# A change to a kernel

A Trainium2 kernel in Tile for eight cores. Each change is traced through the code before it is run; then its result is given, and at the end why.

## The inputs

From the reference program:

~~~python
kernel_name = 'mk_rec_standalone_d1_rec_r8_c9d8d2'
_drawn_inputs = setup_float32
def setup_float32(seed: int=0):
    np.random.seed(seed)
    _w = jnp.asarray
    def _rec_inputs():
        import jax
        import jax.numpy as jnp
        _rk = jax.random.key(0)
        r_x = -0.0002422 + 0.999987 * jax.random.normal(jax.random.fold_in(_rk, 1), (2048, 50, 32), jnp.float32)
        return r_x
    r_x = _rec_inputs()
    def _L0_rec_setup():
        import jax, jax.numpy as jnp
        import numpy as np
        B, N, D, T, HOPS = (2048, 50, 32, 2, 1)
        key = jax.random.key(0)
        ks = jax.random.split(key, 12)
        s = 0.05
        return {'x': jax.random.normal(ks[0], (B, N, D), jnp.float32), 'masker_param': jax.random.normal(ks[1], (T, N * D, N * N), jnp.float32) * s, 'masker_bias': jax.random.normal(ks[2], (T, N * N), jnp.float32) * s, 'weight': jax.random.normal(ks[3], (HOPS, D, D), jnp.float32) * s, 'w_ih': jax.random.normal(ks[4], (3 * D, D), jnp.float32) * s, 'w_hh': jax.random.normal(ks[5], (3 * D, D), jnp.float32) * s, 'b_ih': jax.random.normal(ks[6], (3 * D,), jnp.float32) * s, 'b_hh': jax.random.normal(ks[7], (3 * D,), jnp.float32) * s, 'bn_gamma': jnp.ones((T * N * D,), jnp.float32), 'bn_beta': jnp.zeros((T * N * D,), jnp.float32), 'ln_gamma': jnp.ones((T, N, D), jnp.float32), 'ln_beta': jnp.zeros((T, N, D), jnp.float32), 'attn_w': jax.random.normal(ks[8], (1, D), jnp.float32) * s, 'attn_b': jax.random.normal(ks[9], (1,), jnp.float32) * s}
    _L0_rec_all = _L0_rec_setup()
    _L0_rec_in = {k: v for k, v in _L0_rec_all.items() if k in ('masker_param', 'masker_bias', 'weight', 'w_ih', 'w_hh', 'b_ih', 'b_hh', 'bn_gamma', 'bn_beta', 'ln_gamma', 'ln_beta', 'attn_w', 'attn_b')}
    del _L0_rec_all
    return {'r_x': r_x, 'L0_rec_masker_param': _L0_rec_in['masker_param'], 'L0_rec_masker_bias': _L0_rec_in['masker_bias'], 'L0_rec_weight': _L0_rec_in['weight'], 'L0_rec_w_ih': _L0_rec_in['w_ih'], 'L0_rec_w_hh': _L0_rec_in['w_hh'], 'L0_rec_b_ih': _L0_rec_in['b_ih'], 'L0_rec_b_hh': _L0_rec_in['b_hh'], 'L0_rec_bn_gamma': _L0_rec_in['bn_gamma'], 'L0_rec_bn_beta': _L0_rec_in['bn_beta'], 'L0_rec_ln_gamma': _L0_rec_in['ln_gamma'], 'L0_rec_ln_beta': _L0_rec_in['ln_beta'], 'L0_rec_attn_w': _L0_rec_in['attn_w'], 'L0_rec_attn_b': _L0_rec_in['attn_b']}
def setup_float32(seed=0):
    import zlib
    import numpy as np
    out = dict(_drawn_inputs(seed))
    spreads = {'L0_rec_bn_gamma': (1.0, 0.2),
     'L0_rec_bn_beta': (0.0, 0.1),
     'L0_rec_ln_gamma': (1.0, 0.2),
     'L0_rec_ln_beta': (0.0, 0.1)}
    factors = {'L0_rec_masker_param': 4.958,
     'L0_rec_masker_bias': 8.0,
     'L0_rec_b_ih': 5.531,
     'L0_rec_b_hh': 5.806}
    for name, (base, spread) in spreads.items():
        noise = np.random.default_rng([zlib.crc32(name.encode()), seed]).standard_normal(out[name].shape)
        drawn = base * np.exp(spread * noise) if base else spread * noise
        out[name] = jnp.asarray(drawn.astype(out[name].dtype))
    for name, factor in factors.items():
        out[name] = (out[name] * factor).astype(out[name].dtype)
    return out
def setup_inputs():
    return {k: jnp.asarray(v).astype(jnp.bfloat16) for k, v in setup_float32(0).items()}
~~~

## The kernel

This version passes the check below.

~~~python
import numpy as np
import concourse.bass as bass
import concourse.tile as tile
from concourse import mybir
from concourse.masks import make_identity
F32 = mybir.dt.float32
BF = mybir.dt.bfloat16
AF = mybir.ActivationFunctionType
OP = mybir.AluOpType
AX = mybir.AxisListType
ET = mybir.EngineType
def input_shard_spec():
    return {"r_x": (("core_a", "core_b", "hbm"), None, None)}
def bcast(ap, axis, n):
    a = ap.unsqueeze(axis)
    shape = list(a.shape)
    shape[axis] = n
    return a.to_broadcast(shape)
def kernel(tc, ins, outs):
    nc = tc.nc
    with (
        tc.sbuf_pool(name="const", bufs=1) as cp,
        tc.sbuf_pool(name="wpool", bufs=3) as wpool,
        tc.sbuf_pool(name="work", bufs=3) as wk,
        tc.sbuf_pool(name="big", bufs=1) as bg,
        tc.psum_pool(name="psum", bufs=8) as pp,
        tc.manual_schedule(engines={ET.PE, ET.Pool, ET.Activation, ET.DVE}),
    ):
        body(nc, tc, ins, outs, cp, wpool, wk, bg, pp)
def body(nc, tc, ins, outs, cp, wpool, wk, bg, pp):
    out = outs[0]
    x = ins["r_x"]
    wp = ins["L0_rec_masker_param"]
    wb = ins["L0_rec_masker_bias"]
    NB, N, D, T = 256, 50, 32, 2
    ND = N * D
    NP = 25
    NL = 50
    GRP = [list(range(8))]
    PH = [(0, 20), (20, 40), (40, 50)]
    Y = bg.tile([128, 2, 2, 32, 50], BF, name="Y")
    Yf = Y[:].rearrange("p t h d n -> p (t h d n)")
    x_sb = Yf[:, 3200:6400].rearrange("p (h e) -> p h e", h=2)
    xr3 = x.rearrange("(p h) n d -> h p (n d)", h=2)
    nc.sync.dma_start(out=x_sb[:, 0, :], in_=xr3[0])
    wtiles = {}
    def load_w(Q, split=False):
        L0, L1 = 4 * Q, min(4 * Q + 4, NL)
        w = wpool.tile([128, 13, 400], BF, name="w")
        for t in range(T):
            a, b = max(L0, NP * t), min(L1, NP * t + NP)
            if a >= b:
                continue
            o = slice(100 * (a - L0), 100 * (b - L0))
            s = wp[t, :, 100 * (a - NP * t) : 100 * (b - NP * t)]
            nc.sync.dma_start(out=w[:, 0:6, o], in_=s[0:768, :].rearrange("(k p) f -> p k f", p=128))
            nc.sync.dma_start(out=w[:, 6:12, o], in_=s[768:1536, :].rearrange("(k p) f -> p k f", p=128))
            if split:
                nc.sync.dma_start(out=x_sb[:, 1, :], in_=xr3[1])
            nc.sync.dma_start(out=w[0:64, 12, o], in_=s[1536:1600, :])
            nc.sync.dma_start(
                out=w[64:65, 12, o], in_=wb[t : t + 1, 100 * (a - NP * t) : 100 * (b - NP * t)]
            )
        wtiles[Q] = w
    load_w(0, split=True)
    load_w(1)
    load_w(2)
    ident = cp.tile([128, 128], BF, name="ident")
    make_identity(nc, ident[:])
    wsm = cp.tile([96, 3, D], BF, name="wsm")
    nc.vector.memset(wsm[:], 0.0)
    nc.gpsimd.dma_start(out=wsm[0:96, 0, :], in_=ins["L0_rec_w_ih"][:, :])
    nc.gpsimd.dma_start(out=wsm[0:96, 1, :], in_=ins["L0_rec_w_hh"][:, :])
    nc.gpsimd.dma_start(out=wsm[0:32, 2, :], in_=ins["L0_rec_weight"][0, :, :])
    bb = cp.tile([3, 2, D], BF, name="bb")
    nc.gpsimd.dma_start(out=bb[:, 0, :], in_=ins["L0_rec_b_ih"].rearrange("(g d) -> g d", g=3))
    nc.gpsimd.dma_start(out=bb[:, 1, :], in_=ins["L0_rec_b_hh"].rearrange("(g d) -> g d", g=3))
    awr = cp.tile([1, 33], BF, name="awr")
    nc.gpsimd.dma_start(out=awr[:, 0:32], in_=ins["L0_rec_attn_w"][:, :])
    nc.gpsimd.dma_start(out=awr[:, 32:33], in_=ins["L0_rec_attn_b"].rearrange("(o d) -> o d", o=1))
    h_sb = bg.tile([128, NL, 128], BF, name="h_sb")
    nat = h_sb[0:50, 0:4, :].rearrange("p v (h e) -> p v h e", h=2)
    nc.gpsimd.dma_start(
        out=nat[:, 0, 0, :], in_=ins["L0_rec_bn_gamma"].rearrange("(l e) -> l e", e=64)
    )
    nc.gpsimd.dma_start(
        out=nat[:, 1, 0, :], in_=ins["L0_rec_bn_beta"].rearrange("(l e) -> l e", e=64)
    )
    lnp = [ins["L0_rec_ln_gamma"], ins["L0_rec_ln_beta"]]
    for k in range(2):
        nc.gpsimd.dma_start(
            out=nat[:, 2 + k, 0, :], in_=lnp[k].rearrange("t (p r) d -> (t p) (r d)", r=2)
        )
    xblk = bg.tile([128, 128, 2, 64], BF, name="xblk")
    xbz = xblk[:].rearrange("p b s e -> p (b s e)").bitcast(F32)
    nc.gpsimd.memset(xbz[:, 0:4096], 0.0)
    zero = cp.tile([128, 1], F32, name="zero")
    nc.vector.memset(zero[:], 0.0)
    nc.scalar.copy(xbz[:, 4096:8192].unsqueeze(1), bcast(zero[:], 2, 4096))
    CL = cp.tile([100, 2, 2, 2, 32], BF, name="CL")
    nc.vector.memset(CL[:], 0.0)
    onh = cp.tile([100, 2], BF, name="onh")
    xn = x.rearrange("(p h) n d -> h n p d", h=2)
    def load_xb(h, r):
        with nc.allow_non_contiguous_dma(reason="64 B rows of x"):
            nc.sync.dma_start(
                out=xblk[64 * r : 64 * r + 50, :, 1 - h, 32 * r : 32 * r + 32], in_=xn[h]
            )
    def load_cl():
        for k in range(2):
            for h in range(2):
                nc.sync.dma_start(
                    out=CL[50 * h : 50 * h + 50, :, h, k, :], in_=lnp[k].rearrange("t n d -> n t d")
                )
    load_xb(0, 0)
    adjb = []
    for s in range(3):
        a = bg.tile([128, 2, 8, 64], BF, name=f"adj{s}")
        nc.vector.memset(a[:, :, :, 50:64], 0.0)
        adjb.append(a)
    xT = bg.tile([128, 13, 2, 128], BF, name="xT")
    nc.vector.memset(xT[64:128, 12, :, :], 0.0)
    nc.vector.memset(xT[64:65, 12, :, :], 1.0)
    def x_trans(h):
        for g in range(0, 13, 4):
            n = min(4, 13 - g)
            pt = pp.tile([128, 8, 128], BF, name="ps")
            for s in range(n):
                kt = g + s
                w = 128 if kt < 12 else 64
                nc.tensor.transpose(pt[0:w, s, :], x_sb[:, h, kt * 128 : kt * 128 + w], ident[:])
            if g == 12:
                nc.vector.tensor_copy(xT[0:64, 12, h, :], pt[0:64, 0, :])
            else:
                nc.vector.tensor_copy(xT[:, g : g + n, h, :], pt[:, 0:n, :])
    def warm(n):
        pt = pp.tile([128, 8, 128], BF, name="ps")
        for s in range(n):
            nc.tensor.transpose(pt[:, s % 8, :], ident[:], ident[:])
    warm(22)
    x_trans(0)
    warm(18)
    adjT = bg.tile([128, NL, 2, 128], BF, name="adjT")
    GA = [bg.tile([128, NL, 128], BF, name=f"GA{i}") for i in range(2)]
    xG = bg.tile([128, 28, 128], BF, name="xG")
    def main(Q, h, mid=None):
        npr = min(4, NL - 4 * Q)
        nn, nw = 2 * npr, 100 * npr
        w = wtiles[Q]
        ps = pp.tile([128, 512], F32, name="ps")
        for kt in range(13):
            K = 128 if kt < 12 else 65
            nc.tensor.matmul(
                ps[:, 0:nw], lhsT=xT[0:K, kt, h, :], rhs=w[0:K, kt, 0:nw],
                start=(kt == 0), stop=(kt == 12),
            )
            if kt == 6 and mid is not None:
                mid()
        a = adjb[Q % 3]
        nc.scalar.activation(
            a[:, h, 0:nn, 0:50], ps[:, 0:nw].rearrange("p (n m) -> p n m", m=50), AF.Relu
        )
    def norm(Q, split=False):
        npr = min(4, NL - 4 * Q)
        nn = 2 * npr
        a = adjb[Q % 3]
        rs = wk.tile([128, 2, 8], F32, name="rs")
        for hs in ([slice(0, 1), slice(1, 2)] if split else [slice(0, 2)]):
            nc.vector.tensor_reduce(out=rs[:, hs, 0:nn], in_=a[:, hs, 0:nn, 0:50], axis=AX.X, op=OP.add)
            nc.vector.tensor_scalar(rs[:, hs, 0:nn], rs[:, hs, 0:nn], 1e-6, None, op0=OP.add)
            nc.vector.reciprocal(rs[:, hs, 0:nn], rs[:, hs, 0:nn])
            for h in range(hs.start, hs.stop):
                eng = nc.gpsimd if (not split and True) else nc.vector
                eng.tensor_tensor(
                    a[:, h, 0:nn, 0:50], a[:, h, 0:nn, 0:50], bcast(rs[:, h, 0:nn], 2, 50), op=OP.mult
                )
    def trans(Q):
        npr = min(4, NL - 4 * Q)
        a = adjb[Q % 3]
        pt = pp.tile([128, 8, 128], BF, name="ps")
        for s in range(npr):
            for h in range(2):
                nc.tensor.transpose(
                    pt[:, 2 * s + h, :], a[:, h, 2 * s : 2 * s + 2, :].rearrange("p a m -> p (a m)"),
                    ident[:],
                )
        nc.vector.tensor_copy(
            adjT[:, 4 * Q : 4 * Q + npr].rearrange("p l h b -> p (l h) b"), pt[:, 0 : 2 * npr, :]
        )
    def agg(ph, b0, nb):
        L0, L1 = PH[ph]
        n2 = 2 * (L1 - L0)
        ps = pp.tile([128, 512], F32, name="ps")
        for i in range(nb):
            nc.tensor.matmul(
                ps[:, i * n2 : i * n2 + n2],
                lhsT=xblk[:, b0 + i].rearrange("p s e -> p (s e)"),
                rhs=adjT[:, L0:L1, :, b0 + i], start=True, stop=True,
            )
        pv = ps[:, 0 : nb * n2].rearrange("p (b l h) -> p l h b", b=nb, h=2)
        nc.vector.tensor_copy(GA[1][0:64, L0:L1, b0 : b0 + nb], pv[0:64, :, 1, :])
        nc.scalar.copy(GA[0][64:128, L0:L1, b0 : b0 + nb], pv[64:128, :, 0, :])
    stt = [cp.tile([128, 2, b - a], F32, name=f"stt{i}") for i, (a, b) in enumerate(PH)]
    gst = {}
    bst = [cp.tile([128, b - a, 6], F32, name=f"bst{i}") for i, (a, b) in enumerate(PH)]
    def ginfo(Q):
        L0 = 4 * Q
        npr = min(4, NL - L0)
        ph = [i for i, (a, b) in enumerate(PH) if a <= L0 < b][0]
        p0 = L0 if L0 < 25 else L0 - 25
        return L0, L0 + npr, npr, npr * 128, ph, L0 - PH[ph][0], p0
    def gA(Q):
        L0, L1, npr, e, ph, lo, p0 = ginfo(Q)
        pg = [pp.tile([128, 512], F32, name="ps") for _ in range(3)]
        for g in (0, 2, 1):
            for s in range(2):
                nc.tensor.matmul(
                    pg[g][64 * s : 64 * s + 64, 0:e], lhsT=WS[:, s, g, :], rhs=GA[s][:, L0:L1, :],
                    start=True, stop=True,
                )
        r_ = wk.tile([128, 512], BF, name="r_")
        z_ = wk.tile([128, 512], BF, name="z_")
        p_ = wk.tile([128, 512], BF, name="p_")
        nc.scalar.activation(r_[:, 0:e], pg[0][:, 0:e], AF.Sigmoid, bias=bias[:, 0:1])
        nc.scalar.activation(p_[:, 0:e], pg[2][:, 0:e], AF.Identity, bias=bias[:, 2:3])
        nc.vector.tensor_mul(r_[:, 0:e], p_[:, 0:e], r_[:, 0:e])
        nc.scalar.activation(z_[:, 0:e], pg[1][:, 0:e], AF.Sigmoid, bias=bias[:, 1:2])
        gst[Q] = (r_, z_, p_)
    def gB(Q):
        L0, L1, npr, e, ph, lo, p0 = ginfo(Q)
        r_, z_, p_ = gst[Q]
        n_ = wk.tile([128, 512], BF, name="n_")
        xv = xG[:, p0 : p0 + npr, :].rearrange("p l b -> p (l b)")
        hv = h_sb[:, L0:L1, :].rearrange("p l b -> p (l b)")
        nc.scalar.activation(n_[:, 0:e], r_[:, 0:e], AF.Tanh)
        nc.vector.tensor_sub(p_[:, 0:e], xv, n_[:, 0:e])
        nc.vector.tensor_mul(p_[:, 0:e], z_[:, 0:e], p_[:, 0:e])
        nc.vector.tensor_add(hv, n_[:, 0:e], p_[:, 0:e])
        gst[Q] = n_
    def gC(Q):
        L0, L1, npr, e, ph, lo, p0 = ginfo(Q)
        d_ = gst[Q]
        if Q < 12:
            for j in range(npr):
                nc.vector.bn_stats(out=bst[ph][:, lo + j, :], in_=h_sb[:, L0 + j, :])
            return
        nc.vector.tensor_reduce(
            out=stt[ph][:, 0, lo : lo + npr], in_=h_sb[:, L0:L1, :], axis=AX.X, op=OP.add
        )
        for j in range(npr):
            nc.scalar.activation(
                d_[:, j * 128 : j * 128 + 128], h_sb[:, L0 + j, :], AF.Square,
                accum_out=stt[ph][:, 1, lo + j : lo + j + 1],
            )
    def fin(ph, lo=0, hi=None):
        hi = PH[ph][1] - PH[ph][0] if hi is None else hi
        n = hi - lo
        bv = bst[ph][:, lo:hi, :].rearrange("p l (e k) -> p (l e) k", e=2)
        tq = cp.tile([128, n, 2], F32, name=f"tq{ph}")
        tqv = tq[:].rearrange("p l e -> p (l e)")
        nc.vector.tensor_mul(tqv, bv[:, :, 1], bv[:, :, 1])
        nc.vector.tensor_tensor(stt[ph][:, 0, lo:hi], bst[ph][:, lo:hi, 1], bst[ph][:, lo:hi, 4], op=OP.add)
        nc.vector.scalar_tensor_tensor(tqv, in0=tqv, scalar=64.0, in1=bv[:, :, 2], op0=OP.mult, op1=OP.add)
        nc.vector.tensor_scalar_mul(stt[ph][:, 0, lo:hi], stt[ph][:, 0, lo:hi], 64.0)
        nc.vector.tensor_tensor(stt[ph][:, 1, lo:hi], tq[:, :, 0], tq[:, :, 1], op=OP.add)
    ab_ = {}
    mhalf = cp.tile([128, 20], F32, name="mhalf")
    nc.vector.memset(mhalf[:], -0.5)
    def bn_exchange(ph):
        nc2 = 2 * (PH[ph][1] - PH[ph][0])
        stall = cp.tile([128, 8, nc2], F32, name=f"stall{ph}")
        with tc.collective(replica_groups=GRP, shared_outs=[stall[:]], sems=1) as cc:
            (recv,) = cc.sems
            cc.remote_dma_broadcast_einops(
                stall[:], stt[ph][:].rearrange("p a b -> p (a b)"), remote_sem=recv,
                repeat="R p f -> S p R f",
            )
            cc.wait_inc(recv, 16, acquire=[stall[:]])
        ab_[ph] = stall
    def bn_coef(ph):
        L0, L1 = PH[ph]
        n = L1 - L0
        stall = ab_[ph]
        sg = cp.tile([128, 2 * n], F32, name=f"sg{ph}")
        nc.vector.tensor_reduce(
            out=sg[:], in_=stall[:].rearrange("p r f -> p f r"), axis=AX.X, op=OP.add
        )
        pf = pp.tile([128, 512], F32, name="ps")
        nc.tensor.matmul(pf[:, 0 : 2 * n], lhsT=Ff[:], rhs=sg[:], start=True, stop=True)
        mean = cp.tile([128, n], F32, name=f"mean{ph}")
        nc.vector.tensor_scalar_mul(mean[:], pf[:, 0:n], 1.0 / 2048)
        m2 = cp.tile([128, n], F32, name=f"m2{ph}")
        nc.vector.tensor_mul(m2[:], mean[:], mean[:])
        var = cp.tile([128, n], F32, name=f"var{ph}")
        nc.vector.scalar_tensor_tensor(
            var[:], in0=pf[:, n : 2 * n], scalar=1.0 / 2048, in1=m2[:], op0=OP.mult, op1=OP.subtract
        )
        nc.vector.tensor_scalar(var[:], var[:], 0.0, 1e-5, op0=OP.max, op1=OP.add)
        a_ = cp.tile([128, n], F32, name=f"a{ph}")
        nc.gpsimd.tensor_tensor(a_[:], var[:], mhalf[:, 0:n], op=OP.pow)
        ab_[ph] = (a_, mean)
    def bn_coef2(ph):
        L0, L1 = PH[ph]
        n = L1 - L0
        a_, mean = ab_[ph]
        nc.vector.tensor_mul(a_[:], a_[:], prm[:, 0, L0:L1])
        c_ = cp.tile([128, n], F32, name=f"c{ph}")
        nc.vector.tensor_mul(c_[:], a_[:], mean[:])
        nc.vector.tensor_sub(c_[:], prm[:, 1, L0:L1], c_[:])
        ab_[ph] = (a_, c_)
    S = cp.tile([128, NL, 8], F32, name="S")
    XE = ["p", "vavp", "vap"]
    def yprep(ph, lo, hi):
        L0 = PH[ph][0]
        a_, c_ = ab_[ph]
        for L in range(lo, hi):
            k = L - L0
            e = XE[ph][k % len(XE[ph])]
            if e == "a":
                nc.scalar.activation(
                    h_sb[:, L, :], h_sb[:, L, :], AF.Identity, scale=a_[:, k : k + 1], bias=c_[:, k : k + 1]
                )
            else:
                eng = nc.gpsimd if e == "p" else nc.vector
                eng.tensor_scalar(
                    h_sb[:, L, :], h_sb[:, L, :], a_[:, k : k + 1], c_[:, k : k + 1], op0=OP.mult, op1=OP.add
                )
        q_ = adjT[:, lo:hi, 0, :]
        if ph == 0:
            nc.gpsimd.tensor_mul(q_, h_sb[:, lo:hi, :], h_sb[:, lo:hi, :])
        else:
            nc.vector.tensor_mul(q_, h_sb[:, lo:hi, :], h_sb[:, lo:hi, :])
    def ystage(ph, lo, hi):
        n = hi - lo
        t, p0 = lo // 25, lo % 25
        q_ = adjT[:, lo:hi, 0, :]
        ps = pp.tile([128, 512], F32, name="ps")
        pv = ps[:, 0 : n * 136].rearrange("p (l e) -> p l e", e=136)
        for j in range(n):
            nc.tensor.matmul(pv[:, j, 0:134], lhsT=h_sb[:, lo + j, :], rhs=DG[:, lo + j, :], start=True, stop=True)
            nc.tensor.matmul(pv[:, j, 134:136], lhsT=q_[:, j, :], rhs=m2b[:], start=True, stop=True)
        nc.vector.tensor_copy(S[:, lo:hi, :], pv[:, :, 128:136])
        nc.scalar.copy(
            Y[:, t, :, :, 2 * p0 : 2 * p0 + 2 * n].rearrange("p h d (l r) -> p l (h d) r", r=2),
            pv[:, :, 0:128].rearrange("p l (e r) -> p l e r", r=2),
        )
    main(0, 0, mid=lambda: x_trans(1))
    main(0, 1)
    norm(0)
    identf = cp.tile([128, 128], F32, name="identf")
    nc.vector.tensor_copy(identf[:], ident[:])
    Ff = cp.tile([128, 128], F32, name="Ff")
    for h in range(2):
        nc.vector.tensor_add(Ff[:, 64 * h : 64 * h + 64], identf[:, 0:64], identf[:, 64:128])
    m4 = cp.tile([128, 4], F32, name="m4")
    nc.vector.tensor_reduce(
        out=m4[:], in_=ident[:].rearrange("p (q d) -> p q d", q=4), axis=AX.X, op=OP.add
    )
    on1 = cp.tile([100, 2], F32, name="on1")
    nc.vector.tensor_reduce(out=on1[:, 0:1], in_=ident[0:100, 0:50], axis=AX.X, op=OP.add)
    nc.vector.tensor_reduce(out=on1[:, 1:2], in_=ident[0:100, 50:100], axis=AX.X, op=OP.add)
    nc.vector.tensor_copy(onh[:], on1[:])
    m2b = cp.tile([128, 2], BF, name="m2b")
    nc.vector.tensor_copy(m2b[:, 0:1], m4[:, 0:1])
    nc.vector.tensor_add(m2b[:, 0:1], m4[:, 0:1], m4[:, 1:2])
    nc.vector.tensor_add(m2b[:, 1:2], m4[:, 2:3], m4[:, 3:4])
    ones_f = cp.tile([128, 128], BF, name="ones_f")
    nc.vector.memset(ones_f[:], 1.0)
    xg_s = Yf[:, 0:3200].rearrange("b (p h e) -> b p h e", p=25, h=2)
    nc.gpsimd.tensor_copy(
        xg_s.rearrange("b p h e -> b h p e"), x_sb.rearrange("b h (p e) -> b h p e", e=64)
    )
    main(1, 0)
    bsum = cp.tile([3, 4, D], F32, name="bsum")
    bs1 = cp.tile([3, D], F32, name="bs1")
    nc.vector.tensor_add(bs1[:], bb[:, 0, :], bb[:, 1, :])
    nc.vector.tensor_copy(bsum[:], bcast(bs1[:], 1, 4))
    awq = cp.tile([1, 4, D], BF, name="awq")
    nc.vector.tensor_copy(awq[:], bcast(awr[:, 0:32], 1, 4))
    natr = h_sb[0:50, 4:8, :].rearrange("p v (h e) -> p v h e", h=2)
    nc.vector.tensor_copy(natr, bcast(nat[:, :, 0, :], 2, 2))
    whr = cp.tile([96, 4, D], BF, name="whr")
    nc.vector.tensor_copy(whr[:], bcast(wsm[0:96, 1, :], 1, 4))
    pt = pp.tile([128, 8, 128], BF, name="ps")
    nc.tensor.transpose(pt[:, 0, 0:96], whr[:].rearrange("p r d -> p (r d)"), ident[0:96, 0:96])
    nc.tensor.transpose(pt[0:32, 1, 0:96], wsm[0:96, 0, :], ident[0:96, 0:96])
    nc.tensor.transpose(pt[0:32, 2, 0:32], wsm[0:32, 2, :], ident[0:32, 0:32])
    whh = cp.tile([128, 96], BF, name="whh")
    wihT = cp.tile([32, 96], BF, name="wihT")
    wT = cp.tile([32, 4, 32], BF, name="wT")
    nc.vector.tensor_copy(whh[:], pt[:, 0, 0:96])
    nc.vector.tensor_copy(wihT[:], pt[0:32, 1, 0:96])
    nc.vector.tensor_copy(wT[:], bcast(pt[0:32, 2, 0:32], 1, 4))
    main(1, 1)
    norm(1)
    pw = pp.tile([128, 512], F32, name="ps")
    nc.tensor.matmul(pw[:, 0:96], lhsT=wT[:].rearrange("p r d -> p (r d)"), rhs=wihT[:], start=True, stop=True)
    nc.tensor.matmul(
        pw[:, 96:99], lhsT=bsum[:].rearrange("p r d -> p (r d)"), rhs=identf[0:3, 0:3], start=True, stop=True
    )
    nc.tensor.matmul(
        pw[:, 99:100], lhsT=awq[:].rearrange("p r d -> p (r d)"), rhs=ones_f[0:1, 0:1], start=True, stop=True
    )
    nc.tensor.matmul(pw[:, 100:101], lhsT=ones_f[0:1, :], rhs=awr[:, 32:33], start=True, stop=True)
    wgi = cp.tile([128, 96], BF, name="wgi")
    nc.vector.tensor_copy(wgi[:], pw[:, 0:96])
    bias = cp.tile([128, 5], F32, name="bias")
    nc.vector.tensor_copy(bias[:], pw[:, 96:101])
    pt = pp.tile([128, 8, 128], BF, name="ps")
    for v in range(4):
        nc.tensor.transpose(pt[:, v, 0:50], natr[:, v].rearrange("p h e -> p (h e)"), ident[0:50, 0:50])
    prm = cp.tile([128, 4, 50], F32, name="prm")
    nc.vector.tensor_copy(prm[:], pt[:, 0:4, 0:50])
    WS = cp.tile([128, 2, 3, 64], BF, name="WS")
    nc.vector.memset(WS[:], 0.0)
    for s in range(2):
        for r in range(4):
            src = whh if (r < 2) == (s == 0) else wgi
            nc.gpsimd.tensor_copy(
                WS[32 * r : 32 * r + 32, s, :, 32 * (r % 2) : 32 * (r % 2) + 32],
                src[32 * r : 32 * r + 32, :].rearrange("p (g d) -> p g d", g=3),
            )
    load_w(3)
    load_xb(0, 1)
    trans(0)
    lga = cp.tile([128, 50], F32, name="lga")
    nc.vector.tensor_scalar_mul(lga[:], prm[:, 2, :], bias[:, 3:4])
    lba = cp.tile([128, 50], F32, name="lba")
    nc.vector.tensor_scalar_mul(lba[:], prm[:, 3, :], bias[:, 3:4])
    identp = cp.tile([128, 128], BF, name="identp")
    nc.gpsimd.tensor_copy(
        identp[:].rearrange("p (h d r) -> p h d r", h=2, r=2),
        ident[:].rearrange("p (h r d) -> p h d r", h=2, r=2),
    )
    DG = cp.tile([128, 50, 134], BF, name="DG")
    km = cp.tile([64, 2, 50, 2], BF, name="km")
    nc.vector.tensor_tensor(km[:, 0], bcast(lga[0:64, :], 2, 2), bcast(m4[0:64, 0:2], 1, 50), op=OP.mult)
    nc.vector.tensor_tensor(km[:, 1], bcast(lba[0:64, :], 2, 2), bcast(m4[0:64, 0:2], 1, 50), op=OP.mult)
    def xg_trans(g):
        n = min(8, 25 - g)
        pt = pp.tile([128, 8, 128], BF, name="ps")
        for s in range(n):
            nc.tensor.transpose(pt[:, s, :], xg_s[:, g + s].rearrange("b h e -> b (h e)"), ident[:])
        nc.scalar.copy(xG[:, g : g + n, :], pt[:, 0:n, :])
    main(2, 0)
    xg_trans(0)
    xg_trans(8)
    main(2, 1)
    norm(2)
    load_w(4)
    load_xb(1, 0)
    xg_trans(16)
    xg_trans(24)
    trans(1)
    nc.gpsimd.tensor_copy(xG[:, 25:28, :], xG[:, 0:3, :])
    def ga_copy(s, t):
        o = slice(64 * s, 64 * s + 64)
        nc.gpsimd.tensor_copy(GA[s][o, 25 * t : 25 * t + 25, :], xG[o, 0:25, :])
    dgl = list(range(0, 50, 10))
    def dg_piece():
        if dgl:
            l = dgl.pop(0)
            nc.gpsimd.tensor_tensor(
                DG[:, l : l + 10, 0:128], bcast(identp[:], 1, 10), bcast(prm[:, 2, l : l + 10], 2, 128), op=OP.mult
            )
    ga_copy(0, 0)
    main(3, 0)
    pk = pp.tile([128, 512], F32, name="ps")
    nc.tensor.matmul(
        pk[:, 0:200], lhsT=ones_f[0:64, :], rhs=km[:].rearrange("p k l r -> p (k l r)"), start=True, stop=True
    )
    k2 = cp.tile([128, 2, 50], F32, name="k2")
    k3 = cp.tile([128, 2, 50], F32, name="k3")
    nc.vector.tensor_copy(k2[:].rearrange("p t n -> p (t n)"), pk[:, 0:100])
    nc.vector.tensor_scalar(k3[:].rearrange("p t n -> p (t n)"), pk[:, 100:200], bias[:, 4:5], None, op0=OP.add)
    main(3, 1)
    norm(3)
    ga_copy(1, 0)
    load_w(5)
    load_xb(1, 1)
    trans(2)
    nc.vector.tensor_tensor(
        DG[:, :, 128:132], bcast(lga[:], 2, 4), bcast(m4[:], 1, 50), op=OP.mult
    )
    nc.vector.tensor_copy(DG[:, :, 132:134], bcast(m2b[:], 1, 50))
    main(4, 0)
    main(4, 1)
    norm(4)
    dg_piece()
    load_w(6)
    load_cl()
    trans(3)
    side = []
    def run_side(n):
        for _ in range(n):
            if side:
                side.pop(0)()
    def agg_jobs(ph, nb):
        return [lambda b0=b0: agg(ph, b0, min(nb, 128 - b0)) for b0 in range(0, 128, nb)]
    def step(Q, per):
        main(Q, 0)
        run_side(per)
        main(Q, 1)
        norm(Q, split=(Q == 12))
        if Q + 2 < 13:
            load_w(Q + 2)
        trans(Q - 1)
        run_side(per)
    def flush():
        while side:
            side.pop(0)()
    def y_jobs(ph):
        lo, hi = PH[ph]
        cuts = [(l, min(l + 3, e)) for b, e in ((lo, min(hi, 25)), (max(lo, 25), hi)) for l in range(b, e, 3)]
        prep = [lambda a=a, b=b: yprep(ph, a, b) for a, b in cuts]
        post = [lambda a=a, b=b: ystage(ph, a, b) for a, b in cuts]
        return prep, post
    def run(jobs):
        for j in jobs:
            j()
    pr0, po0 = y_jobs(0)
    pr1, po1 = y_jobs(1)
    pr2, po2 = y_jobs(2)
    def exe(jobs):
        for j in jobs:
            if isinstance(j, list):
                run(j)
            elif isinstance(j, tuple):
                j[0](*j[1:])
            else:
                j()
    def half(Q, h, *jobs, mid=None):
        main(Q, h, mid=None if mid is None else lambda: exe(mid))
        if h == 1:
            norm(Q, split=(Q == 12))
            if Q + 2 < 13:
                load_w(Q + 2)
        exe(jobs)
    half(5, 0)
    half(5, 1, (trans, 4), dg_piece)
    aj = agg_jobs(0, 12)
    half(6, 0, aj[3:6], mid=aj[0:3])
    half(6, 1, (trans, 5), aj[9:], dg_piece, mid=aj[6:9])
    half(7, 0, (gA, 0))
    half(7, 1, (trans, 6), (gB, 0), (gA, 1), dg_piece)
    half(8, 0, (gB, 1), (gC, 0), (gA, 2))
    half(8, 1, (trans, 7), (gB, 2), (gC, 1), (ga_copy, 0, 1), mid=[(gA, 3)])
    half(9, 0, (gB, 3), (gC, 2), (gA, 4), dg_piece)
    half(9, 1, (trans, 8), (gB, 4), (gC, 3), (gC, 4), (fin, 0), (bn_exchange, 0), (ga_copy, 1, 1))
    half(10, 0)
    aj = agg_jobs(1, 12)
    half(10, 1, (trans, 9))
    half(11, 0, aj[3:6], mid=[aj[0:3], (bn_coef, 0)])
    half(11, 1, (bn_coef2, 0), aj[9:], (trans, 10), pr0[0:3], mid=aj[6:9])
    half(12, 0, (gB, 5), (gA, 6), mid=[(gA, 5)])
    half(12, 1, pr0[3:], (gA, 7))
    trans(11)
    gB(6)
    gC(5)
    gA(8)
    trans(12)
    gB(7)
    aj = agg_jobs(2, 24)
    gA(9)
    run(aj[0:2])
    gC(6)
    gB(8)
    run(aj[2:4])
    gC(7)
    gB(9)
    run(aj[4:])
    gC(8)
    gA(10)
    gC(9)
    gA(11)
    gB(10)
    fin(1)
    bn_exchange(1)
    gA(12)
    run(po0[0:3])
    gB(11)
    gC(10)
    gB(12)
    gC(11)
    gC(12)
    fin(2, 0, 8)
    bn_exchange(2)
    run(po0[3:])
    bn_coef(1)
    bn_coef2(1)
    run(pr1[0:4])
    bn_coef(2)
    run(po1[0:2])
    run(pr1[4:])
    run(po1[2:])
    bn_coef2(2)
    run(pr2)
    run(po2)
    warm(30)
    s12 = cp.tile([128, 2, 2], F32, name="s12")
    nc.vector.tensor_reduce(
        out=s12[:].rearrange("p k h -> p (k h)"), in_=S[:, :, 4:8].rearrange("p l k -> p k l"), axis=AX.X, op=OP.add
    )
    nlmu = cp.tile([128, 2], F32, name="nlmu")
    nc.vector.tensor_scalar_mul(nlmu[:], s12[:, 0, :], -1.0 / (T * ND))
    lm2 = cp.tile([128, 2], F32, name="lm2")
    nc.vector.tensor_mul(lm2[:], nlmu[:], nlmu[:])
    lvar = cp.tile([128, 2], F32, name="lvar")
    nc.vector.scalar_tensor_tensor(
        lvar[:], in0=s12[:, 1, :], scalar=1.0 / (T * ND), in1=lm2[:], op0=OP.mult, op1=OP.subtract
    )
    nc.vector.tensor_scalar(lvar[:], lvar[:], 0.0, 1e-5, op0=OP.max, op1=OP.add)
    lrs = cp.tile([128, 2], F32, name="lrs")
    nc.gpsimd.tensor_tensor(lrs[:], lvar[:], mhalf[:, 0:2], op=OP.pow)
    sc = cp.tile([128, 2, 2, 50], F32, name="sc")
    for h in range(2):
        nc.vector.scalar_tensor_tensor(
            sc[:, :, h, :].rearrange("p t (l r) -> p t l r", r=2),
            in0=k2[:].rearrange("p t (l r) -> p t l r", r=2), scalar=nlmu[:, h : h + 1],
            in1=S[:, :, 2 * h : 2 * h + 2].rearrange("p (t l) r -> p t l r", t=2), op0=OP.mult, op1=OP.add,
        )
    for h in range(2):
        nc.vector.scalar_tensor_tensor(
            sc[:, :, h, :], in0=sc[:, :, h, :], scalar=lrs[:, h : h + 1], in1=k3[:], op0=OP.mult, op1=OP.add
        )
    mx = cp.tile([128, 2, 2], F32, name="mx")
    nc.vector.tensor_reduce(out=mx[:], in_=sc[:], axis=AX.X, op=OP.max)
    nc.vector.tensor_tensor(sc[:], sc[:], bcast(mx[:], 3, 50), op=OP.subtract)
    ew = cp.tile([128, 2, 2, 50], BF, name="ew")
    nc.scalar.activation(ew[:], sc[:], AF.Exp)
    acc = pp.tile([128, 512], F32, name="ps")
    pt = pp.tile([128, 8, 128], BF, name="ps")
    for t in range(T):
        nc.tensor.transpose(pt[0:100, t, :], ew[:, t].rearrange("p h n -> p (h n)"), ident[:])
    eT = cp.tile([100, 2, 128], BF, name="eT")
    nc.scalar.copy(eT[:], pt[0:100, 0:2, :])
    pb = pp.tile([128, 512], F32, name="ps")
    for t in range(T):
        nc.tensor.matmul(
            pb[:, 128 * t : 128 * t + 128], lhsT=eT[:, t, :],
            rhs=CL[:, t].rearrange("p h k d -> p (h k d)"), start=True, stop=True,
        )
        nc.tensor.matmul(pb[:, 256 + 2 * t : 258 + 2 * t], lhsT=eT[:, t, :], rhs=onh[:], start=True, stop=True)
    pbs = cp.tile([128, 260], F32, name="pbs")
    nc.scalar.copy(pbs[:], pb[:, 0:260])
    fin_ = {}
    def rsm_block():
        rsm = cp.tile([128, 2, 2], F32, name="rsm")
        nc.vector.reciprocal(rsm[:].rearrange("p t h -> p (t h)"), pbs[:, 256:260])
        kk = cp.tile([128, 2, 2], F32, name="kk")
        nc.gpsimd.tensor_tensor(kk[:], rsm[:], bcast(lrs[:], 1, 2), op=OP.mult)
        nk = cp.tile([128, 2, 2], F32, name="nk")
        nc.gpsimd.tensor_tensor(nk[:], kk[:], bcast(nlmu[:], 1, 2), op=OP.mult)
        pbv = pbs[:, 0:256].rearrange("p (g k d) -> p g k d", k=2, d=32)
        f1 = cp.tile([128, 2, 2, 32], F32, name="f1")
        f1v = f1[:].rearrange("p t h d -> p (t h) d")
        f2 = cp.tile([128, 4, 32], F32, name="f2")
        nc.gpsimd.tensor_tensor(
            f1v, pbv[:, :, 0, :], bcast(nk[:].rearrange("p t h -> p (t h)"), 2, 32), op=OP.mult
        )
        nc.gpsimd.tensor_tensor(
            f2[:], pbv[:, :, 1, :], bcast(rsm[:].rearrange("p t h -> p (t h)"), 2, 32), op=OP.mult
        )
        nc.gpsimd.tensor_tensor(f1v, f1v, f2[:], op=OP.add)
        fin_["kk"], fin_["f1"] = kk, f1
    n0 = 0
    for pc in (14, 14, 12, 10):
        yv = Y[:, :, :, :, n0 : n0 + pc].rearrange("p t h d n -> p (t h) d n")
        ev = ew[:, :, :, n0 : n0 + pc].rearrange("p t h n -> p (t h) n")
        nc.vector.tensor_tensor(yv, yv, bcast(ev, 2, 32), op=OP.mult)
        for n in range(n0, n0 + pc):
            nc.tensor.matmul(
                acc[:, 0:128], lhsT=ident[:], rhs=Y[:, :, :, :, n].rearrange("p t h d -> p (t h d)"),
                start=(n == 0), stop=(n == 49),
            )
        n0 += pc
        if n0 == 28:
            rsm_block()
    kk, f1 = fin_["kk"], fin_["f1"]
    f3 = cp.tile([128, 4, 32], F32, name="f3")
    nc.vector.tensor_tensor(
        f3[:], acc[:, 0:128].rearrange("p (g d) -> p g d", d=32),
        bcast(kk[:].rearrange("p t h -> p (t h)"), 2, 32), op=OP.mult,
    )
    fo = cp.tile([128, 2, 2, 32], BF, name="fo")
    nc.vector.tensor_tensor(
        fo[:].rearrange("p h t d -> p t h d"), f3[:].rearrange("p (t h) d -> p t h d", t=2), f1[:], op=OP.add
    )
    oall = cp.tile([128, 8, 128], BF, name="oall")
    with tc.collective(replica_groups=GRP, shared_outs=[oall[:]], sems=1) as cc:
        (recv,) = cc.sems
        cc.remote_dma_broadcast_einops(
            oall[:], fo[:].rearrange("p h t d -> p (h t d)"), remote_sem=recv,
            repeat="R p f -> S p R f",
        )
        cc.wait_inc(recv, 16, acquire=[oall[:]])
    nc.sync.dma_start(
        out=out.rearrange("(r p h) f -> p r h f", r=8, h=2),
        in_=oall[:].rearrange("p r (h f) -> p r h f", h=2),
    )
~~~

## The check

Each version is built for the chip and then run in the instruction-level simulator with its race detector on. The run must end, and the outputs must be finite and agree with the reference within bounds. A version can fail by a data race, a semaphore race, a deadlock, NaN or inf, wrong values, a read of memory that it has not written, or a refusal by the build. The simulator fills memory that was never written with NaN and refuses most reads of bytes that still belong to an earlier tile. Tile gives a tile its slot at its first write; tiles of one tag take their slots in the order in which the code first writes them, while other ready work may be reordered; a deadlock over slots is found when the kernel is built.

## Change 1, to the kernel above

~~~diff
--- before.py
+++ after.py
@@ -37,7 +37,7 @@
     NP = 25
     NL = 50
     GRP = [list(range(8))]
-    PH = [(0, 20), (20, 40), (40, 50)]
+    PH = [(0, 20), (20, 36), (36, 50)]
     Y = bg.tile([128, 2, 2, 32, 50], BF, name="Y")
     Yf = Y[:].rearrange("p t h d n -> p (t h d n)")
     x_sb = Yf[:, 3200:6400].rearrange("p (h e) -> p h e", h=2)
@@ -143,7 +143,7 @@
     adjT = bg.tile([128, NL, 2, 128], BF, name="adjT")
     GA = [bg.tile([128, NL, 128], BF, name=f"GA{i}") for i in range(2)]
     xG = bg.tile([128, 28, 128], BF, name="xG")
-    def main(Q, h, mid=None):
+    def main(Q, h, mid=None, midk=6):
         npr = min(4, NL - 4 * Q)
         nn, nw = 2 * npr, 100 * npr
         w = wtiles[Q]
@@ -154,7 +154,7 @@
                 ps[:, 0:nw], lhsT=xT[0:K, kt, h, :], rhs=w[0:K, kt, 0:nw],
                 start=(kt == 0), stop=(kt == 12),
             )
-            if kt == 6 and mid is not None:
+            if kt == midk and mid is not None:
                 mid()
         a = adjb[Q % 3]
         nc.scalar.activation(
@@ -187,7 +187,7 @@
         nc.vector.tensor_copy(
             adjT[:, 4 * Q : 4 * Q + npr].rearrange("p l h b -> p (l h) b"), pt[:, 0 : 2 * npr, :]
         )
-    def agg(ph, b0, nb):
+    def agg(ph, b0, nb, eng="b"):
         L0, L1 = PH[ph]
         n2 = 2 * (L1 - L0)
         ps = pp.tile([128, 512], F32, name="ps")
@@ -198,8 +198,10 @@
                 rhs=adjT[:, L0:L1, :, b0 + i], start=True, stop=True,
             )
         pv = ps[:, 0 : nb * n2].rearrange("p (b l h) -> p l h b", b=nb, h=2)
-        nc.vector.tensor_copy(GA[1][0:64, L0:L1, b0 : b0 + nb], pv[0:64, :, 1, :])
-        nc.scalar.copy(GA[0][64:128, L0:L1, b0 : b0 + nb], pv[64:128, :, 0, :])
+        e1 = nc.scalar.copy if eng == "a" else nc.vector.tensor_copy
+        e0 = nc.vector.tensor_copy if eng == "v" else nc.scalar.copy
+        e1(GA[1][0:64, L0:L1, b0 : b0 + nb], pv[0:64, :, 1, :])
+        e0(GA[0][64:128, L0:L1, b0 : b0 + nb], pv[64:128, :, 0, :])
     stt = [cp.tile([128, 2, b - a], F32, name=f"stt{i}") for i, (a, b) in enumerate(PH)]
     gst = {}
     bst = [cp.tile([128, b - a, 6], F32, name=f"bst{i}") for i, (a, b) in enumerate(PH)]
@@ -297,7 +299,11 @@
         )
         nc.vector.tensor_scalar(var[:], var[:], 0.0, 1e-5, op0=OP.max, op1=OP.add)
         a_ = cp.tile([128, n], F32, name=f"a{ph}")
-        nc.gpsimd.tensor_tensor(a_[:], var[:], mhalf[:, 0:n], op=OP.pow)
+        if ph == 2:
+            nc.scalar.activation(var[:], var[:], AF.Sqrt)
+            nc.vector.reciprocal(a_[:], var[:])
+        else:
+            nc.gpsimd.tensor_tensor(a_[:], var[:], mhalf[:, 0:n], op=OP.pow)
         ab_[ph] = (a_, mean)
     def bn_coef2(ph):
         L0, L1 = PH[ph]
@@ -309,7 +315,7 @@
         nc.vector.tensor_sub(c_[:], prm[:, 1, L0:L1], c_[:])
         ab_[ph] = (a_, c_)
     S = cp.tile([128, NL, 8], F32, name="S")
-    XE = ["p", "vavp", "vap"]
+    XE = ["pa", "vap", "vap"]
     def yprep(ph, lo, hi):
         L0 = PH[ph][0]
         a_, c_ = ab_[ph]
@@ -344,7 +350,7 @@
             Y[:, t, :, :, 2 * p0 : 2 * p0 + 2 * n].rearrange("p h d (l r) -> p l (h d) r", r=2),
             pv[:, :, 0:128].rearrange("p l (e r) -> p l e r", r=2),
         )
-    main(0, 0, mid=lambda: x_trans(1))
+    main(0, 0, mid=lambda: x_trans(1), midk=10)
     main(0, 1)
     norm(0)
     identf = cp.tile([128, 128], F32, name="identf")
@@ -381,17 +387,18 @@
     nc.vector.tensor_copy(natr, bcast(nat[:, :, 0, :], 2, 2))
     whr = cp.tile([96, 4, D], BF, name="whr")
     nc.vector.tensor_copy(whr[:], bcast(wsm[0:96, 1, :], 1, 4))
-    pt = pp.tile([128, 8, 128], BF, name="ps")
-    nc.tensor.transpose(pt[:, 0, 0:96], whr[:].rearrange("p r d -> p (r d)"), ident[0:96, 0:96])
-    nc.tensor.transpose(pt[0:32, 1, 0:96], wsm[0:96, 0, :], ident[0:96, 0:96])
-    nc.tensor.transpose(pt[0:32, 2, 0:32], wsm[0:32, 2, :], ident[0:32, 0:32])
     whh = cp.tile([128, 96], BF, name="whh")
     wihT = cp.tile([32, 96], BF, name="wihT")
     wT = cp.tile([32, 4, 32], BF, name="wT")
-    nc.vector.tensor_copy(whh[:], pt[:, 0, 0:96])
-    nc.vector.tensor_copy(wihT[:], pt[0:32, 1, 0:96])
-    nc.vector.tensor_copy(wT[:], bcast(pt[0:32, 2, 0:32], 1, 4))
-    main(1, 1)
+    def prep_t():
+        pt = pp.tile([128, 8, 128], BF, name="ps")
+        nc.tensor.transpose(pt[:, 0, 0:96], whr[:].rearrange("p r d -> p (r d)"), ident[0:96, 0:96])
+        nc.tensor.transpose(pt[0:32, 1, 0:96], wsm[0:96, 0, :], ident[0:96, 0:96])
+        nc.tensor.transpose(pt[0:32, 2, 0:32], wsm[0:32, 2, :], ident[0:32, 0:32])
+        nc.vector.tensor_copy(whh[:], pt[:, 0, 0:96])
+        nc.vector.tensor_copy(wihT[:], pt[0:32, 1, 0:96])
+        nc.vector.tensor_copy(wT[:], bcast(pt[0:32, 2, 0:32], 1, 4))
+    main(1, 1, mid=prep_t, midk=8)
     norm(1)
     pw = pp.tile([128, 512], F32, name="ps")
     nc.tensor.matmul(pw[:, 0:96], lhsT=wT[:].rearrange("p r d -> p (r d)"), rhs=wihT[:], start=True, stop=True)
@@ -495,8 +502,11 @@
         for _ in range(n):
             if side:
                 side.pop(0)()
-    def agg_jobs(ph, nb):
-        return [lambda b0=b0: agg(ph, b0, min(nb, 128 - b0)) for b0 in range(0, 128, nb)]
+    def agg_jobs(ph, nb, engs="b"):
+        return [
+            lambda b0=b0, e=engs[i % len(engs)]: agg(ph, b0, min(nb, 128 - b0), e)
+            for i, b0 in enumerate(range(0, 128, nb))
+        ]
     def step(Q, per):
         main(Q, 0)
         run_side(per)
@@ -536,67 +546,57 @@
             if Q + 2 < 13:
                 load_w(Q + 2)
         exe(jobs)
-    half(5, 0)
-    half(5, 1, (trans, 4), dg_piece)
     aj = agg_jobs(0, 12)
-    half(6, 0, aj[3:6], mid=aj[0:3])
-    half(6, 1, (trans, 5), aj[9:], dg_piece, mid=aj[6:9])
-    half(7, 0, (gA, 0))
-    half(7, 1, (trans, 6), (gB, 0), (gA, 1), dg_piece)
-    half(8, 0, (gB, 1), (gC, 0), (gA, 2))
-    half(8, 1, (trans, 7), (gB, 2), (gC, 1), (ga_copy, 0, 1), mid=[(gA, 3)])
-    half(9, 0, (gB, 3), (gC, 2), (gA, 4), dg_piece)
-    half(9, 1, (trans, 8), (gB, 4), (gC, 3), (gC, 4), (fin, 0), (bn_exchange, 0), (ga_copy, 1, 1))
-    half(10, 0)
-    aj = agg_jobs(1, 12)
-    half(10, 1, (trans, 9))
-    half(11, 0, aj[3:6], mid=[aj[0:3], (bn_coef, 0)])
-    half(11, 1, (bn_coef2, 0), aj[9:], (trans, 10), pr0[0:3], mid=aj[6:9])
-    half(12, 0, (gB, 5), (gA, 6), mid=[(gA, 5)])
-    half(12, 1, pr0[3:], (gA, 7))
+    half(5, 0, dg_piece)
+    half(5, 1, aj[0:3], dg_piece, mid=[(trans, 4)])
+    half(6, 0, aj[6:9], dg_piece, mid=aj[3:6])
+    half(6, 1, (gA, 0), dg_piece, mid=[aj[9:], (trans, 5)])
+    half(7, 0, (gB, 0), (gA, 1))
+    half(7, 1, (gB, 1), (gC, 0), (gA, 2), mid=[(trans, 6)])
+    half(8, 0, (gB, 2), (gC, 1), (gA, 3), (ga_copy, 0, 1))
+    half(8, 1, (gB, 3), (gC, 2), (gA, 4), mid=[(trans, 7)])
+    half(9, 0, (gB, 4), (gC, 3), (gC, 4), (fin, 0), (bn_exchange, 0), (ga_copy, 1, 1))
+    half(9, 1, mid=[(trans, 8)])
+    aj = agg_jobs(1, 16)
+    half(10, 0, aj[3:6], (bn_coef, 0), mid=aj[0:3])
+    half(10, 1, (gA, 5), mid=[aj[6:], (trans, 9)])
+    half(11, 0, (bn_coef2, 0), (gB, 5), (gA, 6), pr0[0:2])
+    half(11, 1, (gB, 6), (gC, 5), (gA, 7), pr0[2:3], mid=[(trans, 10)])
+    half(12, 0, (gB, 7), (gC, 6), (gA, 8), pr0[3:5], po0[0:2])
+    half(12, 1, (gB, 8), (gC, 7), pr0[5:], po0[2:4])
     trans(11)
-    gB(6)
-    gC(5)
-    gA(8)
     trans(12)
-    gB(7)
-    aj = agg_jobs(2, 24)
+    aj = agg_jobs(2, 16, "ava")
+    run(aj[0:4])
+    gC(8)
+    run(aj[4:])
+    fin(1)
+    bn_exchange(1)
     gA(9)
-    run(aj[0:2])
-    gC(6)
-    gB(8)
-    run(aj[2:4])
-    gC(7)
+    gA(10)
     gB(9)
-    run(aj[4:])
-    gC(8)
-    gA(10)
     gC(9)
     gA(11)
     gB(10)
-    fin(1)
-    bn_exchange(1)
+    gC(10)
     gA(12)
-    run(po0[0:3])
+    bn_coef(1)
     gB(11)
-    gC(10)
+    gC(11)
     gB(12)
-    gC(11)
     gC(12)
-    fin(2, 0, 8)
+    fin(2, 0, 12)
     bn_exchange(2)
-    run(po0[3:])
-    bn_coef(1)
     bn_coef2(1)
-    run(pr1[0:4])
+    run(po0[4:])
+    run(pr1)
+    run(po1)
+    warm(30)
     bn_coef(2)
-    run(po1[0:2])
-    run(pr1[4:])
-    run(po1[2:])
     bn_coef2(2)
     run(pr2)
     run(po2)
-    warm(30)
+    warm(20)
     s12 = cp.tile([128, 2, 2], F32, name="s12")
     nc.vector.tensor_reduce(
         out=s12[:].rearrange("p k h -> p (k h)"), in_=S[:, :, 4:8].rearrange("p l k -> p k l"), axis=AX.X, op=OP.add
~~~

### Trace

1. The diff, hunk by hunk.
- `PH` becomes (0,20), (20,36), (36,50). The shapes of `stt`, `bst`, `stall`, `sg`, `mean`, `var`, `a_`, `c_` and `tq` follow it, as do the columns in `agg` and the job cuts.
- `main` gains `midk`.
- `agg` gains `eng`, which selects the two evacuation engines out of PSUM tag `ps` into `GA`.
- `bn_coef` uses `AF.Sqrt` and `reciprocal` for phase 2.
- `XE` strings change the engines of `yprep`.
- `main(0, 0)` runs `x_trans(1)` after kt 10.
- The small weight transposes move into `prep_t`, run in the middle of `main(1, 1)`.
- `agg_jobs` gains `engs`.
- The whole schedule from `half(5, 0)` to the warm calls is rewritten. It touches `adjb`, `adjT`, `GA`, `h_sb`, `Y`, `S`, `wk` tags and `ps` slots.

2. Phase bounds. Do all Q groups fall wholly inside one phase? `ginfo` takes L0 = 4Q. Q 5..8 start at 20, 24, 28, 32 and end at 36, so they are phase 1. Q 9..12 start at 36, 40, 44, 48, phase 2, with lo = 0, 4, 8, 12. Q=12 has npr 2, ending at local 14 = 50-36. `gC` uses `bn_stats` below Q=12 and fills `stt[2]` columns 12:14 directly for Q=12. `fin(2, 0, 12)` covers local 0..11, which Q 9, 10 and 11 fill. `fin(1)` covers 16, filled by Q 5..8. Every column of `stt` has exactly one writer.

3. Widths. `mhalf` is 20 wide and n is 20 or 16 where it is still used. `agg`: phase 0 n2=40, nb=12 gives 480 columns; phase 1 n2=32, nb=16 gives 512; phase 2 n2=28, nb=16 gives 448. All fit the 512 fp32 of one bank. Job counts: phase 0 has 11 (last nb 8), split 0:3, 3:6, 6:9, 9:. Phase 1 has 8, split 0:3, 3:6, 6:. Phase 2 has 8, split 0:4, 4:. No b0 is left out.

4. Space. The per-phase tiles scale with phase width, and the widths still sum to 50. `stall` goes from 1280+1280+640 to 1280+1024+896 bytes, the same 3200. No sum is needed.

5. `agg` engines. With `"b"`: vector then scalar, as before. `"a"`: both `nc.scalar.copy`; `"v"`: both `nc.vector.tensor_copy`. Both engines may read PSUM and write bf16 SBUF, and source and destination partitions are 0:64 or 64:128 on each side. In `agg_jobs`, `e=engs[i % len(engs)]` binds as a default, so a late-binding fault does not arise. Two engines reading different halves of one bank remain under Tile's tracking.

6. `prep_t`. Who writes `whr` and `wsm` before it? `whr` is copied by DVE before `main(1, 1)`, and `wsm` by memset and DMA. The outputs `whh`, `wihT`, `wT` are declared outside and written inside; their first reads are the `pw` matmul and the `WS` copies after `norm(1)`, both later. The name `pt` used afterwards is reassigned by its own `pt = pp.tile(...)`. The open accumulation of `main` sits in another `ps` slot, hence another bank, so the transposes do not clear its written bits.

7. `midk=10` for `x_trans(1)`: `main(0, 0)` reads only `xT[.., 0, ..]`, and `main(0, 1)` follows. Four `ps` tiles open inside `main`, one less than would be needed together with the open bank to trouble eight slots.

8. Slot deadlock. Under `manual_schedule` each listed engine follows code order, so here a `ps` tile must not wait for one whose reader comes later in code. The only tile whose reader comes after a mid is `main`'s own. The mids write 1, 3, 3 (`aj[9:]` two plus `trans`), 3, 3 (`aj[6:]` two plus `trans`) and 1 tiles. Each mid writes fewer tiles than the seven slots beside `main`'s own, so no cycle closes. `gA` opens three and reads all three at once.

9. `adjb` rotation. `main(Q)` overwrites the buffer of Q-3, so `trans(Q-3)` must come first in code. `trans(4)` is in `main(5,1)`, before `main(7)`. `trans(6)` is in `main(7,1)`, before `main(9)`. `trans(9)` is in `main(10,1)`, before `main(12)`. `trans(10)`, `trans(11)`, `trans(12)` have no overwriter left. Each also follows its own `norm`.

10. `agg` sources. Phase 0 needs `trans` 0..4: `trans(4)` is the mid of `half(5,1)` and `aj[0:3]` runs after that main. Phase 1 needs `trans` 5..8: `trans(8)` is in `half(9,1)`, and the first job is in `half(10,0)`. Phase 2 needs 9..12: both `trans(11)` and `trans(12)` precede `run(aj[0:4])`. `aj` is rebound to phase 1 only after all phase 0 slices have been passed on.

11. `gA` sources. `gA(0)` follows `aj[9:]`, `gA(5)` follows `aj[6:]` in the mid of `half(10,1)`, and `gA(9)` follows `run(aj[4:])`. `gA(6)` reads L 24..27, of which 25..27 come from `ga_copy(s, 1)`; those run in `half(8,0)` and `half(9,0)`. Both halves of the `GA` columns that a `gA` reads are written before it.

12. `wk` tags, three slots each. For Q 0..8 at most about two are outstanding: `gB(Q)` precedes `gA(Q+1)`. In the tail: gA9, gA10, gB9, gA11, gB10, gA12, gB11, gB12. At gA12 the slot of gA9 is needed, and gB9 is already in code. No wait points forward. The weights: `load_w(Q + 2)` after `main(Q, 1)` takes the slot of Q-1, already consumed.

13. BatchNorm order. `gC(0..4)`, `fin(0)` and the exchange are in `half(9,0)`; `bn_coef(0)` in `half(10,0)`; `bn_coef2(0)` before `pr0[0:2]`. `gC(8)` follows `gB(8)` and precedes `fin(1)`. `bn_coef(1)` follows `bn_exchange(1)`, and `gC(12)` precedes `bn_exchange(2)`. Could a core's wait on exchange 1 keep a peer from sending it? Every core issues the send before its own wait in the same code, so no cross-core cycle appears. Each exchange has its own `stall` tile and its own `tc.collective`; how the semaphore is allocated is not printed, but its use is unchanged.

14. `Sqrt` path. `var` is clamped to at least 1e-5 by `op0=OP.max, op1=OP.add`, so square root and reciprocal are finite. The Trainium skill's ScalarE page measures `Sqrt` at 58 ULP on [1,2) and advises `Sqrt` with a VectorE reciprocal for rsqrt. The in-place fp32 operand goes DVE, ACT, DVE, dependencies Tile tracks. A table load costs time only.

15. `yprep`/`ystage`. Phase 0 has 7 cuts: `pr0` 0:2, 2:3, 3:5, 5: and `po0` 0:2, 2:4, 4:, each `po0` slice after its preps. Phase 1 has 6 cuts split at 25; phase 2 has 5. The scratch `adjT[:, lo:hi, 0, :]` is overwritten only after that phase's `agg`. `DG` needs five `dg_piece` calls: one before `half(5,0)` and four in halves 5 and 6, total five, before `po0`. The earlier `Y` writes in `half(12,0)` overlay `x_sb` and `xg_s`, whose last readers are `x_trans`, the Pool copy and `xg_trans`, long before.

16. Weighing. No unwritten read, oversize bank, forward slot wait or illegal operand was found. The riskiest new access is the phase 2 statistics split at column 12, closed by `fin(2, 0, 12)` with Q=12 landing at lo 12. The remaining doubt is the collective's unseen internals. The forecast is a pass.

Verdict before the run: it passes the check (chance of passing: 90 in 100).

### Result

The version passed the check.

## Why change 1 passed

A near version read memory that it had not written, or went out of bounds:

~~~text
concourse.bass_interp.WorkerFailure: Worker process crashed during simulation: 1 (exit code 1), 2 (exit code 1), 3 (exit code 1), 4 (exit code 1), 5 (exit code 1), 6 (exit code 1), 7 (exit code 1), 8 (exit code 1)
Worker 1 raised RuntimeError: Attempt to read data for sbuf tensor DG_422 (id: 58) accessed memory that's partially uninitialized
(The other workers' errors are in this exception's `raised`, and on stderr.)
~~~

From that version to this one:

~~~diff
--- before.py
+++ after.py
@@ -551,5 +551,5 @@
     half(5, 1, aj[0:3], dg_piece, mid=[(trans, 4)])
     half(6, 0, aj[6:9], dg_piece, mid=aj[3:6])
-    half(6, 1, (gA, 0), mid=[aj[9:], (trans, 5)])
+    half(6, 1, (gA, 0), dg_piece, mid=[aj[9:], (trans, 5)])
     half(7, 0, (gB, 0), (gA, 1))
     half(7, 1, (gB, 1), (gC, 0), (gA, 2), mid=[(trans, 6)])
~~~

The `DG` table was easy to break, because the schedule was rewritten and its build is spread over `dg_piece` calls inside it. `dgl = list(range(0, 50, 10))` holds five starts, and each call pops one and writes `DG[:, l : l + 10, 0:128]`. This version makes five calls: the one after `norm(4)`, then one each in `half(5, 0)`, `half(5, 1)`, `half(6, 0)` and `half(6, 1)`. All stand before the first `po0` job, and `ystage` reads `rhs=DG[:, lo + j, :]`.

The near version lacks the call in `half(6, 1, (gA, 0), dg_piece, ...)`. Four calls leave start 40 in `dgl`, so columns 0:128 of L 40..49 have no writer. Columns 128:134 are written by two whole-table DVE instructions, which fits the message's "partially uninitialized" for `DG_422`. The message names no instruction; the reader is likely the `ystage` matmul at L = 40.

The deciding rule is the check's: a version can fail by a read of memory that it has not written. The count comes from the code. The kernel before the change also made five calls, after `norm(4)` and in `half(5, 1)`, `half(6, 1)`, `half(7, 1)` and `half(9, 0)`.

On a chip. No chip run of this version is shown, and a pass in the simulator leaves that open.

The trace in hindsight. The forecast was right. Step 15 decided it: "`DG` needs five `dg_piece` calls", and it counts five before `po0`. Step 16 nevertheless ranks the statistics split as riskiest, while the near version broke at `DG`.

Step 7 is false: "one less than would be needed together with the open bank to trouble eight slots". Four tiles plus `main`'s own make five of eight.

Step 8's list of mids is incomplete: it leaves out the one-tile mids `(trans, 6)`, `(trans, 7)` and `(trans, 8)` in `half(7, 1)`, `half(8, 1)` and `half(9, 1)`. No mid from `half(5, 0)` on writes more than three tiles, and the four of `x_trans(1)` are fewer than seven too, so its conclusion stands.

Step 13 is false: "`gC(0..4)`, `fin(0)` and the exchange are in `half(9,0)`". `gC` 0, 1 and 2 stand in `half(7, 1)`, `half(8, 0)` and `half(8, 1)`; 3 and 4 stand in `half(9, 0)`. The order still holds.

Step 15 is loose on one point: the `Y` writes in `half(12, 0)` have `t` = 0, so they land in columns 0:3200 of `Yf`, which is `xg_s` alone. `x_sb` is columns 3200:6400 and is first overwritten by later `ystage` jobs with `t` = 1.

Step 13's doubt about unprinted semaphore allocation is settled for this check by the pass.

To carry over. When a schedule is rewritten and a table is filled by calls that each pop one piece from a list, count the calls against the pieces and check that the last call precedes the first read.
